# A change to a kernel

A Trainium2 kernel in raw Bass. Each change is traced through the code before it is run; then its result is given, and at the end why.

## The inputs

From the reference program:

~~~python
kernel_name = 'mk_conv_seq_d4_conv_nchw512_r2_7fae48'
~~~

The reference program's inputs, by name, type and shape:

~~~text
x: float32 [4, 256, 32, 32]
L0_conv_Wq: float32 [32, 256]
L0_conv_bq: float32 [32]
L0_conv_Wk: float32 [32, 256]
L0_conv_bk: float32 [32]
L0_conv_Wv: float32 [256, 256]
L0_conv_bv: float32 [256]
L0_conv_gamma: float32 [1]
L1_conv_gn_scale: float32 [256]
L1_conv_gn_bias: float32 [256]
L1_conv_wq: float32 [256, 256]
L1_conv_bq: float32 [256]
L1_conv_wk: float32 [256, 256]
L1_conv_bk: float32 [256]
L1_conv_wv: float32 [256, 256]
L1_conv_bv: float32 [256]
L1_conv_wo: float32 [256, 256]
L1_conv_bo: float32 [256]
L2_conv_ln1_g: float32 [256]
L2_conv_ln1_b: float32 [256]
L2_conv_wq: float32 [256, 256]
L2_conv_wkv: float32 [256, 64]
L2_conv_wo: float32 [256, 256]
L2_conv_ln2_g: float32 [256]
L2_conv_ln2_b: float32 [256]
L2_conv_ff_ln1_g: float32 [256]
L2_conv_ff_ln1_b: float32 [256]
L2_conv_ff_w1: float32 [256, 256]
L2_conv_ff_b1: float32 [256]
L2_conv_ff_ln2_g: float32 [256]
L2_conv_ff_ln2_b: float32 [256]
L2_conv_ff_w2: float32 [256, 256]
L2_conv_ff_b2: float32 [256]
L3_conv_norm_g: float32 [256]
L3_conv_norm_b: float32 [256]
L3_conv_wq: float32 [256, 256]
L3_conv_bq: float32 [256]
L3_conv_wk: float32 [256, 256]
L3_conv_bk: float32 [256]
L3_conv_wv: float32 [256, 256]
L3_conv_bv: float32 [256]
L3_conv_wo: float32 [256, 256]
L3_conv_bo: float32 [256]
~~~

## The kernel

This version passes the check below. Parts that the changes do not touch are left out, as marked.

~~~python
from contextlib import ExitStack
import concourse.bass as bass
from concourse import mybir
F32 = mybir.dt.float32
F32R = mybir.dt.float32r
BF16 = mybir.dt.bfloat16
ALU = mybir.AluOpType
ACT = mybir.ActivationFunctionType
AX_X = mybir.AxisListType.X
P = 128
B, C, N = 4, 256, 1024
CT = C // P
NT = N // P
HALF = 512
NB = N // HALF
TPH = HALF // P
# ... lines 17 to 19 left out
SLOTS = 4
ACC = 3
VECS = ["L0_bv", "L1_g", "L1_b", "L1_bq", "L1_bk", "L1_bv", "L1_bo", "L2_ln1_g", "L2_ln1_b",
# ... lines 23 to 29 stand in the diff
FEED_FORWARD = ("wo", "ln2b", "f1b", "ta", "w1", "f2b", "tg", "w2")
FILLS = ("xt", "xn", "q2", "kv", "vt", "wo", "ta", "w1", "tg", "w2")
LAG = 2
NORM_PIECES = 6
def attention_order(layer):
# ... lines 35 to 41 stand in the diff
            out.append(("s", i + 3))
        if TPH - 1 <= i < NT - 1:
            out.append(("o", 0, i - TPH + 1))
    if layer != "L1":
        out[-2:] = [out[-1], out[-2]]
    last = [("o", 1, i) for i in range(TPH)]
    if layer == "L1":
        last = [("xt", 0), last[0], last[1], ("xn", 0), last[2], ("q2", 0), last[3]]
# ... lines 50 to 53 left out
        hg, ib = blocks[k]
# ... lines 55 to 73 left out
    for k, (hg, ib) in enumerate(blocks):
# ... lines 75 to 100 left out
def ring_units():
    units = []
    last = [-1] * SLOTS
    def add(name, eng, held):
        s = min((s for s in range(SLOTS) if s != ACC or not held), key=lambda s: last[s])
        last[s] = len(units)
        units.append((name, eng, s, (0, 1)))
    def accumulated(name, eng, banks):
        last[ACC] = len(units)
        units.append((name, eng, ACC, banks))
    def attention(l):
        held = False
        for e in attention_order(l):
            held = held or e == ("s", NT - 2)
            if e[0] == "o":
                ct, j0 = divmod(e[2] * TPH, NT)
# ... lines 117 to 125 left out
    for l in ("L1", "L3"):
        if l == "L3":
            held = False
            for e in causal_schedule():
# ... lines 130 to 134 left out
                        accumulated(event_name(e), "act", (0, 1))
                        held = e[1] + 1 < len(causal_blocks())
# ... lines 137 to 144 stand in the diff
    kinds = ("q", "k", "v", "t", "xn", "kv", "ta")
    return [u[0] for u in units if u[0].split(".")[1].rstrip("0123456789") in kinds]
def build(nc, t):
# ... lines 148 to 166 left out
    H_PARTS = 5
# ... lines 168 to 176 left out
    with ExitStack() as ctx:
        def sem(name):
            return ctx.enter_context(nc.semaphore(name))
# ... lines 180 to 189 left out
        def shared(name, shape, at, dtype=F32):
            return place(name, shape, at, dtype)[0]
        def sb(name, shape, dtype=F32):
            tensor, end = place(name, shape, top[0], dtype)
            top[0] = (end + 31) // 32 * 32
            return tensor
        def pair(name, shape, at=None):
            size = 4
            for d in shape[1:]:
                size *= d
            if at is None:
                return sb(f"{name}_hi", shape, F32R), sb(f"{name}_lo", shape, F32R)
            return shared(f"{name}_hi", shape, at, F32R), shared(f"{name}_lo", shape, at + size, F32R)
        KIB = 1024
        r_xin, r_x, r_q, r_k, r_v = region(8), region(8), region(16), region(16), region(16)
# ... lines 205 to 219 stand in the diff
        max_cols = shared("max_cols", [P, 2, TPH, P], r_k + 8 * KIB)
        sums = shared("sums", [P, 2, HALF], r_k + 12 * KIB)
        heads_out = pair("heads_out", [P, HG, N], r_v)
        cprobs = shared("cprobs", [P, 4, 4, HALF], r_t)
        qs = shared("qs", [P, NB, HEADS, HALF], r_t + 32 * KIB, F32R)
# ... lines 225 to 229 left out
        raw_at = [r_t]
        def raw(name, shape):
            tensor, raw_at[0] = place(name, shape, raw_at[0])
            return tensor
        raw_qk0 = raw("raw_qk0", [P, 2, CT, P])
# ... lines 235 to 250 stand in the diff
        wo2, ffw1, ffw2 = pair("wo2", [P, HG, C]), pair("ffw1", [P, CT, C]), pair("ffw2", [P, CT, C])
        bq2, bkv2 = sb("bq2", [P, HG]), sb("bkv2", [P, 1])
        bqk0 = sb("bqk0", [P, 2])
        gamma = sb("gamma", [P, 1])
        ln1_scaled = sb("ln1_scaled", [P, CT])
        vecs = sb("vecs", [P, len(VECS), CT])
        rows = sb("rows", [P, len(ROWS), C])
        consts = sb("consts", [P, 3, P])
        ones = sb("ones", [P, DH])
        half_neg = sb("half_neg", [P, 4])
# ... lines 261 to 266 stand in the diff
        gn_sq, gn_sc, gn_msc, gn_nb = (sb(f"gn_{s}", [P, CT]) for s in ("sq", "sc", "msc", "nb"))
        var_eps, rstd = sb("var_eps", [P, NORMS, 4]), sb("rstd", [P, NORMS, 4])
        ln_stats, ln_mv = sb("ln_stats", [P, NORMS, TPH, 6]), sb("ln_mv", [P, NORMS, TPH, 2])
        part_max = sb("part_max", [P, TPH, 2, 4])
        cmax = sb("cmax", [P, 2, TPH, 4])
# ... lines 272 to 277 left out
        ring = ctx.enter_context(nc.psum_tensor("ring", [P, SLOTS, 2, HALF], F32))
        acc = ring[:, ACC, :, :]
        weights_in = {l: sem(f"weights_in_{l}") for l in ("L0", "L1", "L2", "L3")}
# ... lines 281 to 284 left out
        y_free = sem("y_free")
        ring_filled = sem("ring_filled")
# ... lines 287 to 289 left out
        row_max_ready = sem("row_max_ready")
# ... lines 291 to 293 left out
        h_hi, h_lo = sem("h_hi"), sem("h_lo")
# ... lines 295 to 305 left out
        prep_hi = sem("prep_hi")
# ... lines 307 to 310 left out
        def slot(name):
            return ring[:, where[name][0], :, :]
        def flat(name):
            return slot(name).rearrange("p b n -> p (b n)")
        def wait_read(eng, b, name):
            e = reader[name]
            eng.wait_ge(act_read if e == "act" else dve_read, (b + 1) * total[e] + rank[name])
        def wait_filled(eng, b, name):
            eng.wait_ge(ring_filled, b * U + (number[name] + 1))
        def wait_hi(eng, b, name):
            eng.wait_ge(hi_ready, b * SPLITS + (half_no[name] + 1))
        def vec(name, ct):
            return vecs[:, VECS.index(name), ct:ct + 1]
# ... lines 324 to 328 left out
        ], "L1": [], "L2": [], "L3": []}
        LOADS["L0"].append((bqk0[:, :], t["L0_bqk"]))
        for i in range(2):
# ... lines 332 to 338 stand in the diff
        LOADS["L2"].append((rows[:, :, :], t["rows"].partition_broadcast(P)))
        def wait_loaded(eng, group):
            eng.wait_ge(weights_in[group], 16 * len(LOADS[group]))
        SPLIT = {"L0": [(raw_qk0[:, i, c, :], wqk0, (i, c), 1.0)
                        for i in range(2) for c in range(CT)] + [(raw_v0[:, c, :], wv0, (c,), gamma[:, 0:1])
                                                                  for c in range(CT)], "L2": []}
        for c in range(CT):
            SPLIT["L2"] += [(raw_q2[:, c, :], wq2, (c,), ln1_scaled[:, c:c + 1]),
                            (raw_kv2[:, c, :], wkv2, (c,), vec("L2_ln1_g", c)),
# ... lines 348 to 361 stand in the diff
            x_dram = t["x"].rearrange("b (c p) h w -> b p c (h w)", p=P)
            y_dram = t["out"].rearrange("b (c p) h w -> b p c (h w)", p=P)
            for group, loads in LOADS.items():
                if group == "L3":
# ... lines 366 to 368 left out
            sp.sem_inc(y_free, 1)
            def moves(b):
                for ib in range(NB):
                    sl = slice(ib * HALF, (ib + 1) * HALF)
                    wait_read(sp, b, event_name(("q2", ib)))
                    for a in range(4):
                        for g, src in enumerate((q2[0], q2[0], q2[1])):
                            sp.dma_start(qs[DH * g:DH * (g + 1), ib, a::4, :].bitcast(F32),
                                         src[DH * a:DH * (a + 1), :, sl].bitcast(F32)).then_inc(stack_in[ib][a // 2], 16)
# ... lines 378 to 382 left out
                for ib in range(NB):
                    wait_read(sp, b, f"L3.o{ib}{CT - 1}")
                    sl = slice(ib * HALF, (ib + 1) * HALF)
                    sp.dma_start(y_dram[b][:, :, sl], y[:, :, sl]).then_inc(y_out, 16)
                sp.wait_ge(y_out, b * (16 * NB) + 16 * NB)
                sp.sem_inc(y_free, 1)
            with sp.Fori(0, B - 1) as b:
                wait_read(sp, b, f"L0.o{NB - 1}{CT - 1}")
# ... lines 391 to 423 left out
        def _(pe):
            mm = nc.tensor.matmul
            PASSES = ((0, 0), (0, 1), (1, 0))
            def open_unit(b, name):
                s, banks = where[name]
                before = {}
                for bank in banks:
                    same = [i for i, u in enumerate(units) if u[2] == s and bank in u[3]]
                    earlier = [i for i in same if i < number[name]]
                    i, back = (earlier[-1], 0) if earlier else (same[-1], 1)
                    key = (units[i][1], back)
                    before[key] = max(before.get(key, i), i)
                for (_, back), i in before.items():
                    wait_read(pe, b - back if back else b, units[i][0])
                return slot(name)
            def product(out, terms, first=True, last=True):
                every = [(w[i], m[j]) for w, m in terms for i, j in PASSES]
                for n, (w, m) in enumerate(every):
                    ins = mm(out, w, m, start=first and n == 0, stop=last and n == len(every) - 1)
                return ins
            def output_products(l, out):
                wait_loaded(pe, l)
                for ci in range(CT):
                    for m in range(CT):
                        mm(out[:, ci, 0:C], raws[l, "wv"][:, m, ci * P:(ci + 1) * P], raws[l, "woT"][:, m, :],
# ... lines 449 to 456 stand in the diff
            wait_loaded(pe, "L2")
            out = ring[:, 1, 0, :]
            for hg in range(HG):
                for c in range(CT):
                    mm(out[:, hg:hg + 1], raw_q2[:, c, hg * P:(hg + 1) * P], vec("L2_ln1_b", c),
# ... lines 462 to 471 left out
            def project(b, name, weights, src, sl):
                o = open_unit(b, name)
                for bank, w in enumerate(weights):
                    last = product(o[:, bank, :], [([w(i, c) for i in (0, 1)], [s[:, c, sl] for s in src])
                                                   for c in range(CT)])
                last.then_inc(ring_filled, 1)
            def token_project(b, name, src, w, t0, n=TPH):
                o = open_unit(b, name).rearrange("p b (s c) -> p (b s) c", c=C)
                for i in range(n):
                    sl = slice((t0 + i) * P, (t0 + i + 1) * P)
                    last = product(o[:, i, :], [([s[:, c, sl] for s in src], [u[:, c, :] for u in w])
                                                for c in range(CT)])
                last.then_inc(ring_filled, 1)
            def full_attention(b, l):
                def scores(ti):
                    o = open_unit(b, f"{l}.s{ti}")
                    ts = slice(ti * P, (ti + 1) * P)
                    for hf in range(NB):
                        keys = slice(hf * HALF, (hf + 1) * HALF)
# ... lines 491 to 497 stand in the diff
                    o = open_unit(b, f"{l}.t{ti}").rearrange("p b (s n) -> p (b s) n", n=P)
                    pe.wait_ge(probs_scaled, b * (3 * NT) + FULL_NO[l] * NT + ti + 1)
                    for j in range(NT):
                        last = nc.tensor.transpose(o[:, j, :], probs[:, ti % 2, j * P:(j + 1) * P], ident)
                    last.then_inc(ring_filled, 1)
                def values(ib, quarter):
                    ct, j0 = divmod(quarter * TPH, NT)
                    if j0 == 0:
                        open_unit(b, f"{l}.o{ib}{ct}")
                    last = product(acc[:, ct, :], [([s[:, j, ct * P:(ct + 1) * P] for s in vt],
                                                    [s[:, ib, j, :] for s in probsT])
                                                   for j in range(j0, j0 + TPH)],
# ... lines 510 to 526 stand in the diff
                        _, ib, quarter = e
                        if quarter == 0:
# ... lines 529 to 532 left out
            def token_half(hf):
                return slice(hf * HALF, (hf + 1) * HALF)
            def both(w):
                return [lambda i, c, ms=slice(m * P, (m + 1) * P): w[i][:, c, ms] for m in range(CT)]
            def group_normed(b, l):
# ... lines 538 to 540 left out
                mm(o[:, 0, 0:2 * CT], group_mean, gn_in[:, :, :].rearrange("p c s -> p (c s)"),
                   start=True, stop=True).then_inc(ring_filled, 1)
                pe.wait_ge(h_hi, b * H_PARTS + 2 * n)
# ... lines 544 to 549 left out
                pe.wait_ge(h_lo, b * H_PARTS + 2 * n)
                for m in range(CT):
                    for c in range(CT):
# ... lines 553 to 561 stand in the diff
                if kind not in FILLS:
                    return
                name = event_name(e)
                sl = token_half(hf)
                t0, n = PARTS[hf]
                at = (t0 % TPH) * P
                if kind == "xt":
                    wait_read(pe, b, f"L1.o{hf}{CT - 1}")
# ... lines 570 to 574 left out
                    last.then_inc(ring_filled, 1)
                elif kind in ("xn", "ta", "tg"):
                    if kind == "xn":
                        t0, n = hf * TPH, TPH
                    pe.wait_ge(ln_ready, b * len(ready) + ready.index(e) + 1)
# ... lines 580 to 582 left out
                            last = nc.tensor.transpose(o[:, c, i * P:(i + 1) * P], an[:, t0 + i, c * P:(c + 1) * P],
                                                       ident)
# ... lines 585 to 593 stand in the diff
                    for i in range(TPH):
                        last = nc.tensor.transpose(o[:, 0, i * P:(i + 1) * P],
                                                   an[:, 2 * hf + i // 2, (i % 2) * P:(i % 2 + 1) * P], ident)
                    last.then_inc(ring_filled, 1)
# ... lines 598 to 603 left out
                elif kind == "w2":
# ... lines 605 to 615 left out
                    last.then_inc(ring_filled, 1)
            def causal_layer(b):
                for e in schedule:
# ... lines 619 to 625 left out
                    if e[0] == "max":
                        _, _, ti, _, lo, hi, two = e
# ... lines 628 to 639 left out
                        last.then_inc(ring_filled, 1)
                    elif e[0] == "shift":
# ... lines 642 to 645 left out
                        last.then_inc(ring_filled, 1)
                    elif e[0] == "exp":
# ... lines 648 to 658 left out
                        last.then_inc(ring_filled, 1)
                    else:
# ... lines 661 to 664 left out
                        if jt == 0:
                            open_unit(b, event_name(e))
                            if hg == 0:
                                wait_read(pe, b, f"L2.vt{ib}")
# ... lines 669 to 678 left out
                        if jt == last_jt:
                            last.then_inc(ring_filled, 1)
            with pe.Fori(0, B) as b:
                pe.wait_ge(h_lo, b * H_PARTS + 1)
                for i, name in enumerate(("L0.q", "L0.k")):
# ... lines 684 to 687 left out
                    last.then_inc(ring_filled, 1)
# ... lines 689 to 693 left out
        def _(act):
            A = nc.scalar.activation
            act.wait_ge(prep_vecs, 1)
            for l in SPLIT_ORDER:
                wait_loaded(act, l)
                for src, two, idx, g in SPLIT[l]:
                    A(part(two, 0, idx), src, ACT.Identity, scale=g).then_inc(prep_hi, 1)
# ... lines 701 to 707 stand in the diff
                wait_filled(act, b, name)
                A(dst, flat(name) if src is None else src, ACT.Identity, bias=bias,
                  scale=scale).then_inc(hi_ready, 1)
            def full_attention(b, l):
                def exp(ti):
                    act.wait_ge(row_max_ready, b * (3 * NT) + FULL_NO[l] * NT + ti + 1)
                    if ti >= 2:
                        wait_filled(act, b, f"{l}.t{ti - 2}")
                    A(probs[:, ti % 2, :], flat(f"{l}.s{ti}"), ACT.Exp, bias=neg_max[:, ti:ti + 1],
                      accum_out=row_sum[:, ti:ti + 1]).then_inc(act_read, 1)
                def turned(ti):
                    ts = slice((ti % TPH) * P, (ti % TPH + 1) * P)
# ... lines 720 to 735 stand in the diff
                        exp(ti + 2)
            def pair_hi(b, name, dst, bias):
                wait_filled(act, b, name)
                for m in range(CT):
                    last = A(dst(m), slot(name)[:, m, :], ACT.Identity, bias=bias(m))
                last.then_inc(hi_ready, 1)
            def token_half(hf):
# ... lines 743 to 750 stand in the diff
                for hf in range(NB):
                    for c in range(CT):
                        last = A(h[0][:, c, token_half(hf)], x[:, c, token_half(hf)], ACT.Identity,
# ... lines 754 to 761 stand in the diff
                if kind not in FILLS:
                    return
                name = event_name(e)
                sl = token_half(hf)
                t0, n = PARTS[hf]
                tokens = slice(t0 * P, (t0 + n) * P)
                cols = slice((t0 % TPH) * P, (t0 % TPH + n) * P)
                if kind == "xt":
                    wait_filled(act, b, name)
# ... lines 771 to 777 stand in the diff
                    pair_hi(b, name, lambda m: q2[0][:, m, sl], lambda m: bq2[:, m:m + 1])
                elif kind == "kv":
                    wait_filled(act, b, name)
                    A(an[3 * DH:P, 2 * hf:2 * hf + 2, :].rearrange("p t c -> p (t c)"), slot(name)[3 * DH:P, 0, :],
                      ACT.Identity, bias=bkv2[3 * DH:P, :])
                    hi(b, name, ks[0:3 * DH, sl], slot(name)[0:3 * DH, 0, :], bias=bkv2[0:3 * DH, :])
                elif kind == "tg":
                    wait_filled(act, b, name)
                    for c in range(CT):
                        last = A(gelu[:, c, tokens], slot(name)[:, c, 0:n * P], ACT.Gelu,
                                 scale=vec("L2_f2_g", c), bias=vec("L2_f2_b", c))
# ... lines 789 to 794 left out
            def causal_layer(b):
                for e in schedule:
                    if len(e) == 2 and e[0] != "shift":
                        stage(b, e)
                    elif e[0] == "shift":
                        wait_filled(act, b, event_name(e))
                        nc.scalar.copy(max_rows[:, e[1] % 2, :], slot(event_name(e))[:, 0, :]).then_inc(act_read, 1)
# ... lines 802 to 808 left out
                    elif e[0] == "values" and e[2] == TPH * (blocks[e[1]][1] + 1) - 1:
# ... lines 810 to 813 left out
                        nc.scalar.copy(sums[:, 0:banks, :], acc[:, 0:banks, :]).then_inc(act_read, 1)
            act.wait_ge(x_in, 16)
            nc.scalar.copy(h[0][:, :, :], xin[:, :, :]).then_inc(h_hi, 1)
            with act.Fori(0, B) as b:
# ... lines 818 to 826 left out
                wait_filled(act, b, f"L3.o0{CT - 1}")
                act.wait_ge(x_in, b * 16 + 32)
                nc.scalar.copy(h[0][:, :, :], xin[:, :, :]).then_inc(h_hi, 1)
        @block.vector
        def _(dve):
            steps = [0]
            v = nc.vector
            def then(b, ins):
                steps[0] += 1
                ins.then_inc(dve_step, 1)
                dve.wait_ge(dve_step, b * DVE_STEPS + steps[0])
            def f32(ap):
                return ap.bitcast(F32)
            wait_loaded(dve, "L0")
            for c in range(CT):
                v.tensor_copy(f1b_wide[:, c, :], vec("L2_f1_b", c).broadcast_to([P, P]))
            v.tensor_copy(mask[:, 0, :], ident)
# ... lines 844 to 851 stand in the diff
            count = 0
            for l in SPLIT_ORDER:
                for src, two, idx, g in SPLIT[l]:
                    count += 1
                    dve.wait_ge(prep_hi, count)
                    v.scalar_tensor_tensor(out=part(two, 1, idx), in0=src, scalar=g, in1=f32(part(two, 0, idx)),
                                           op0=ALU.mult, op1=ALU.subtract)
# ... lines 859 to 868 stand in the diff
            v.tensor_copy(bkv2[:, :], o[:, 2:3])
            v.tensor_tensor(rows[:, 2, :], rows[:, 2, :], o[:, C:2 * C], ALU.add).then_inc(prep_done, 1)
# ... lines 871 to 873 left out
            def lo(b, name, dst, hi, src=None, bias=None, signal=True):
                wait_hi(dve, b, name)
                src = flat(name) if src is None else src
                if bias is None:
                    ins = v.tensor_tensor(dst, src, f32(hi), ALU.subtract)
                else:
                    ins = v.scalar_tensor_tensor(out=dst, in0=src, scalar=bias, in1=f32(hi), op0=ALU.add,
                                                 op1=ALU.subtract)
                if signal:
                    ins.then_inc(dve_read, 1)
            def pair_lo(b, name, dst, hi, bias):
                wait_hi(dve, b, name)
                for m in range(CT):
                    ins = v.scalar_tensor_tensor(out=dst(m), in0=slot(name)[:, m, :], scalar=bias(m), in1=f32(hi(m)),
                                                 op0=ALU.add, op1=ALU.subtract)
                ins.then_inc(dve_read, 1)
            def token_half(hf):
                return slice(hf * HALF, (hf + 1) * HALF)
            def queries_lo(b, l, hf):
# ... lines 893 to 908 stand in the diff
                    v.tensor_scalar(probs[:, ti % 2, :], probs[:, ti % 2, :], row_inv[:, ti:ti + 1],
                                    None, ALU.mult).then_inc(probs_scaled, 1)
                def turned(ti):
                    ts = slice((ti % TPH) * P, (ti % TPH + 1) * P)
                    ap = [s[:, ti // TPH, :, ts] for s in probsT]
                    lo(b, f"{l}.t{ti}", ap[1], ap[0], slot(f"{l}.t{ti}").rearrange("p b (s n) -> p (b s) n", n=P))
# ... lines 915 to 920 stand in the diff
                        wait_read(dve, b, f"{l}.o{ib}{ct}")
                        ins = v.bn_stats(gn_stats[:, ct, ib, :], dst[:, ct, sl])
# ... lines 923 to 944 stand in the diff
                    residual(0, 1)
                    turned(NT - 1)
                else:
                    turned(NT - 1)
# ... lines 949 to 958 left out
            def group_normed(b, l, dst):
# ... lines 960 to 968 left out
                v.tensor_tensor(gn_in[:, :, 1], gn_sq[:, :], var, ALU.add).then_inc(gn_in_ready, 1)
                wait_filled(dve, b, f"{l}.gn")
                v.tensor_copy(gn_out[:, :, :].rearrange("p c s -> p (c s)"),
                              slot(f"{l}.gn")[:, 0, 0:2 * CT]).then_inc(dve_read, 1)
# ... lines 973 to 975 left out
                v.scalar_tensor_tensor(out=var_eps[:, r, 0:CT], in0=gsq, scalar=EPS_GN, in1=gn_sq[:, :],
                                       op0=ALU.add, op1=ALU.subtract).then_inc(var_ready, 1)
# ... lines 978 to 980 left out
                v.tensor_tensor(gn_nb[:, :], vecs[:, VECS.index(f"{l}_b"), :], gn_msc[:, :],
                                ALU.subtract).then_inc(gn_coef_ready, 1)
                dve.wait_ge(gn_coef_ready, b * 2 + n)
                for hf in range(NB):
                    sl = token_half(hf)
                    for c in range(CT):
                        ins = v.tensor_scalar(h_full[:, c, sl], x[:, c, sl], gn_sc[:, c:c + 1], gn_nb[:, c:c + 1],
                                              ALU.mult, ALU.add)
                    then(b, ins)
                    dve.wait_ge(h_hi, b * H_PARTS + 2 * n + hf)
# ... lines 991 to 1000 stand in the diff
                for i in range(n):
                    ins = v.bn_stats(ln_stats[:, r, i, :], src[:, t0 + i, :])
                then(b, ins)
# ... lines 1004 to 1007 left out
                v.tensor_scalar(var_eps[:, r, 0:n], ln_mv[:, r, 0:n, 1], EPS_LN, None, ALU.add).then_inc(var_ready, 1)
                if gain is not None:
                    for i in range(n):
                        ins = v.scalar_tensor_tensor(out=dst[:, t0 + i, :], in0=src[:, t0 + i, :],
# ... lines 1012 to 1014 left out
            def norm_end(b, name, src, t0, n, dst, shift=None):
                r = norm_no[name]
                dve.wait_ge(rstd_ready, b * NORMS + r + 1)
                for i in range(n):
# ... lines 1019 to 1021 left out
                    else:
                        ins = v.scalar_tensor_tensor(out=dst[:, t0 + i, :], in0=src[:, t0 + i, :],
# ... lines 1024 to 1028 left out
            def stage(b, e):
                kind, hf = e
                name = event_name(e)
                sl = token_half(hf)
                t0, n = PARTS[hf]
                ts = slice(t0, t0 + n)
# ... lines 1035 to 1038 left out
                if kind == "xt":
                    if hf == 0:
                        v.memset(ks[3 * DH:3 * DH + 2, :].bitcast(F32), 1.0).then_inc(one_rows, 1)
                    wait_read(dve, b, name)
# ... lines 1043 to 1049 stand in the diff
                elif kind == "kv":
                    kv = slot(name)[:, 0, :]
                    wait_hi(dve, b, name)
                    lo(b, name, ks[DH:2 * DH, sl], ks[DH:2 * DH, sl], kv[DH:2 * DH, :], bias=bkv2[DH:2 * DH, :])
# ... lines 1054 to 1057 left out
                elif kind == "wo":
                    wait_filled(dve, b, name)
                    v.tensor_tensor(xs[:, ts, :], tiles, xs[:, ts, :], ALU.add).then_inc(dve_read, 1)
# ... lines 1061 to 1069 left out
                elif kind == "w1":
                    wait_filled(dve, b, name)
                    v.tensor_tensor(an[:, ts, :], tiles, rows[:, 2, :].unsqueeze(1).broadcast_to([P, n, C]),
                                    ALU.add).then_inc(dve_read, 1)
# ... lines 1074 to 1077 left out
                elif kind == "tg":
                    wait_read(dve, b, name)
                    then(b, v.tensor_copy(act2[0][:, :, cols], gelu[:, :, tokens]))
                    v.tensor_tensor(act2[1][:, :, cols], gelu[:, :, tokens], f32(act2[0][:, :, cols]),
                                    ALU.subtract).then_inc(act2_ready, 1)
# ... lines 1083 to 1089 left out
            def causal_layer(b):
                for e in schedule:
                    if len(e) == 2 and e[0] != "shift":
                        stage(b, e)
                    elif e[0] == "max":
# ... lines 1095 to 1101 left out
                        v.tensor_reduce(cols if ti < TPH else parts[:, ch, :], slot(name)[:, :, 0:n], AX_X,
                                        ALU.max, negate=True).then_inc(dve_read, 1)
                        if ch == 1:
                            wait_read(dve, b, name)
                            ins = v.tensor_tensor(cols, parts[:, 0, :], parts[:, 1, :], ALU.min)
                            if i == TPH - 1 and two == 1:
                                then(b, ins)
                        if e == last_max[kk]:
# ... lines 1110 to 1113 left out
                            v.tensor_tensor(max_cols[:, s, :, 1:P:DH], cmax[:, s, :, :], f32(cmax_hi[:, s, :, :]),
                                            ALU.subtract).then_inc(max_ready, 1)
                    elif e[0] == "norm":
                        _, kk, piece = e
                        hg, ib = blocks[kk]
                        sl = token_half(ib)
# ... lines 1120 to 1131 left out
                        else:
# ... lines 1133 to 1136 left out
                            v.tensor_tensor(heads_out[1][:, hg, to], sums[:, 0, cs], f32(heads_out[0][:, hg, to]),
                                            ALU.subtract).then_inc(out_ready, 1)
            def split_input(arrived, nth):
                dve.wait_ge(x_in, arrived)
                dve.wait_ge(h_hi, nth)
                v.tensor_tensor(h[1][:, :, :], xin[:, :, :], f32(h[0][:, :, :]), ALU.subtract).then_inc(h_lo, 1)
# ... lines 1143 to 1154 left out
def kernel(**inputs):
# ... lines 1156 to 1166 left out
        _np.eye(P, dtype=_np.float32),
# ... lines 1168 to 1170 left out
    arrays = {
# ... lines 1172 to 1180 left out
        "L2_wkv": _np.concatenate([i["L2_conv_wkv"][:, :DH]] * 3 + [i["L2_conv_wkv"][:, DH:]], axis=1),
        "L2_wo": i["L2_conv_wo"],
# ... lines 1183 to 1190 stand in the diff
    nc = _bacc.Bacc("TRN2", target_bir_lowering=False, num_devices=1)
    tensors = {n[:-5]: nc.dram_tensor(n, a.shape, _mybir.dt.from_np(a.dtype), kind="ExternalInput").ap()
               for n, a in arrays.items()}
    tensors["out"] = nc.dram_tensor("out_dram", (B, C, 32, 32), _mybir.dt.float32, kind="ExternalOutput").ap()
# ... lines 1195 to 1197 left out
~~~

## The check

Each version is built for the chip and then run in the instruction-level simulator with its race detector on. The run must end, and the outputs must be finite and agree with the reference within bounds. A version can fail by a data race, a semaphore race, a deadlock, NaN or inf, wrong values, a read of memory that it has not written, or a refusal by the build. The simulator fills memory that was never written with NaN and refuses most reads of bytes that still belong to an earlier tile.

## Change 1, to the kernel above

~~~diff
--- before.py
+++ after.py
@@ -23,7 +23,7 @@
         "L2_f1_g", "L2_f1_b", "L2_f2_g", "L2_f2_b", "L2_b2", "L3_g", "L3_b", "L3_bq", "L3_bk",
         "L3_bv", "L3_bo"]
 ROWS = ["ln2_g", "ln2_b", "ff_b1"]
-DVE_STEPS = 101
+DVE_STEPS = 117
 def causal_blocks():
     return [(0, 0), (1, 0), (0, 1), (1, 1)]
 PARTS = [(0, 4), (4, 2), (6, 2)]
@@ -35,7 +35,7 @@
     if layer == "L0":
         out = [("v", 0), ("s", 0), ("s", 1), ("s", 2), ("v", 1)]
     else:
-        out = [("q", 1), ("s", 0), ("s", 1), ("v", 0), ("s", 2), ("v", 1)]
+        out = [("v", 0), ("v", 1), ("s", 0), ("s", 1), ("q", 1), ("v", 2), ("s", 2), ("v", 3)]
     for i in range(NT):
         out.append(("t", i))
         if i + 3 < NT:
@@ -137,8 +137,7 @@
                 else:
                     add(event_name(e), "act" if e[0] in ("xt", "shift", "exp", "tg", "w2") else "dve", held)
         add(f"{l}.gn", "dve", False)
-        for u in ("q0", "k0", "k1"):
-            add(f"{l}.{u}", "dve", False)
+        add(f"{l}.q0", "dve", False)
         attention(l)
     return units
 def split_units(units):
@@ -205,15 +204,16 @@
         r_p, r_t, r_s = region(8), region(64), region(8)
         xin = shared("xin", [P, CT, N], r_xin)
         x = shared("x", [P, CT, N], r_x)
-        h = pair("h", [P, CT, N], r_t)
-        q, k = pair("q", [P, CT, N], r_q), pair("k", [P, CT, N], r_k)
+        h = pair("h", [P, CT, N], r_k)
+        h2 = pair("h2", [P, CT, N], r_t)
+        q = pair("q", [P, CT, N], r_q)
         qs0 = shared("qs0", [P, N], r_q, F32R)
-        ks0 = shared("ks0", [P, N], r_k, F32R)
+        ks0 = shared("ks0", [P, N], r_q + 4 * KIB, F32R)
         vt = pair("vt", [P, NT, C], r_v)
         probs = shared("probs", [P, 2, N], r_p)
         probsT = pair("probsT", [P, NB, NT, HALF], r_t)
         h_full = shared("h_full", [P, CT, N], r_p)
-        y = shared("y", [P, CT, N], r_k + 8 * KIB)
+        y = x
         q2 = pair("q2", [P, HG, N], r_q)
         ks = shared("ks", [P, N], r_k, F32R)
         max_rows = shared("max_rows", [P, 2, HALF], r_k + 4 * KIB, F32R)
@@ -235,16 +235,16 @@
         raw_v0 = raw("raw_v0", [P, CT, C])
         raws = {}
         for l in ("L1", "L3"):
-            for w in ("wqT", "wkT", "wv", "woT"):
+            for w in ("wq", "wk", "wv", "woT"):
                 raws[l, w] = raw(f"raw_{l}_{w}", [P, CT, C])
         raw_q2, raw_kv2 = raw("raw_q2", [P, CT, C]), raw("raw_kv2", [P, CT, P])
         raw_o2, raw_w1, raw_w2 = raw("raw_o2", [P, HG, C]), raw("raw_w1", [P, CT, C]), raw("raw_w2", [P, CT, C])
         f1b_wide = raw("f1b_wide", [P, CT, P])
         wqk0, wv0 = pair("wqk0", [P, 2, CT, P]), pair("wv0", [P, CT, C])
-        wq, wk, wvo, bqs, bvo = {}, {}, {}, {}, {}
+        wq, wvo, bqs, bvo = {}, {}, {}, {}
         for l in ("L1", "L3"):
-            wq[l], wk[l] = pair(f"{l}_wq", [P, CT, C]), pair(f"{l}_wk", [P, CT, C])
-            wvo[l] = pair(f"{l}_wvo", [P, CT, C])
+            wq[l] = pair(f"{l}_wqk", [P, CT, C])
+            wvo[l] = pair(f"{l}_wvo", [P, CT, C + 2])
             bqs[l] = sb(f"{l}_bqs", [P, CT])
             bvo[l] = sb(f"{l}_bvo", [P, CT])
         wq2, wkv2 = pair("wq2", [P, CT, C]), pair("wkv2", [P, CT, P])
@@ -261,6 +261,8 @@
         mask = sb("mask", [P, 2, P], BF16)
         ident, group_mean, causal = consts[:, 0, :], consts[:, 1, :], consts[:, 2, :]
         v2 = sb("v2", [P, NT, DH])
+        key_bias = sb("key_bias", [P, NT])
+        shift_max = sb("shift_max", [P, NT])
         neg_max, row_sum, row_inv = sb("neg_max", [P, NT]), sb("row_sum", [P, NT]), sb("row_inv", [P, NT])
         gn_stats = sb("gn_stats", [P, CT, 2 * NB, 6])
         gn_mv, gn_in, gn_out = sb("gn_mv", [P, CT, 2]), sb("gn_in", [P, CT, 2]), sb("gn_out", [P, CT, 2])
@@ -332,7 +334,7 @@
             LOADS["L0"].append((raw_qk0[:, i, :, :], t["L0_WqkT"][i].rearrange("(c p) o -> p c o", p=P)))
         LOADS["L2"].append((raw_kv2[:, :, :], t["L2_wkv"].rearrange("(c p) o -> p c o", p=P)))
         for l in ("L1", "L3"):
-            for w in ("wv", "woT", "wqT", "wkT"):
+            for w in ("wv", "woT", "wq", "wk"):
                 LOADS[l].append((raws[l, w][:, :, :], t[f"{l}_{w}"].rearrange("(c p) o -> p c o", p=P)))
         for dst, w in ((raw_q2, "wq"), (raw_w1, "w1"), (raw_o2, "wo"), (raw_w2, "w2")):
             LOADS["L2"].append((dst[:, :, :], t[f"L2_{w}"].rearrange("(c p) o -> p c o", p=P)))
@@ -348,14 +350,15 @@
                             (raw_o2[:, c, :], wo2, (c,), 1.0),
                             (raw_w1[:, c, :], ffw1, (c,), vec("L2_f1_g", c)),
                             (raw_w2[:, c, :], ffw2, (c,), 1.0)]
-        for l in ("L1", "L3"):
-            SPLIT[l] = [(raws[l, "wqT"][:, c, :], wq[l], (c,), C ** -0.5) for c in range(CT)]
-            SPLIT[l] += [(raws[l, "wkT"][:, c, :], wk[l], (c,), 1.0) for c in range(CT)]
+        SPLIT["L1"], SPLIT["L3"] = [], []
         def part(two, which, idx):
             ap = two[which]
             return ap[:, idx[0], idx[1], :] if len(idx) == 2 else ap[:, idx[0], :]
         SPLIT_ORDER = ("L0", "L1", "L2", "L3")
         OUTPUT_PRODUCT = {"L1": (1, ACC), "L3": (3, 0)}
+        QK_BANK = {"L1": 0, "L3": 1}
+        def qk_product(l):
+            return ring[:, 2, QK_BANK[l], :].rearrange("p (c o) -> p c o", o=C)
         block = ctx.enter_context(nc.Block())
         @block.sync
         def _(sp):
@@ -449,8 +452,19 @@
                            start=m == 0, stop=m == CT - 1)
                 for co in range(CT):
                     for m in range(CT):
-                        last = mm(out[:, co, C:C + 1], raws[l, "woT"][:, m, co * P:(co + 1) * P],
-                                  vec(f"{l}_bv", m), start=m == 0, stop=m == CT - 1)
+                        mm(out[:, co, C:C + 1], raws[l, "woT"][:, m, co * P:(co + 1) * P],
+                           vec(f"{l}_bv", m), start=m == 0, stop=m == CT - 1)
+                    for m in range(CT):
+                        mm(out[:, co, C + 1:C + 2], raws[l, "wk"][:, m, co * P:(co + 1) * P],
+                           vec(f"{l}_bq", m), start=m == 0, stop=m == CT - 1)
+                    for m in range(CT):
+                        mm(out[:, co, C + 2:C + 3], raws[l, "wq"][:, m, co * P:(co + 1) * P],
+                           vec(f"{l}_bk", m), start=m == 0, stop=m == CT - 1)
+                out = qk_product(l)
+                for ci in range(CT):
+                    for m in range(CT):
+                        last = mm(out[:, ci, :], raws[l, "wq"][:, m, ci * P:(ci + 1) * P], raws[l, "wk"][:, m, :],
+                                  start=m == 0, stop=m == CT - 1)
                 last.then_inc(prep_mm, 1)
             wait_loaded(pe, "L0")
             output_products("L1", acc)
@@ -491,7 +505,7 @@
                         if l == "L0":
                             last = mm(o[:, hf, :], qs0[0:3 * DH, ts], ks0[0:3 * DH, keys], start=True, stop=True)
                         else:
-                            last = product(o[:, hf, :], [([s[:, c, ts] for s in q], [s[:, c, keys] for s in k])
+                            last = product(o[:, hf, :], [([s[:, c, ts] for s in q], [s[:, c, keys] for s in h])
                                                          for c in range(CT)])
                     last.then_inc(ring_filled, 1)
                 def turn(ti):
@@ -510,17 +524,28 @@
                                    first=j0 == 0, last=j0 + TPH == NT)
                     if j0 + TPH == NT:
                         last.then_inc(ring_filled, 1)
+                def keyed_values(i):
+                    o = open_unit(b, f"{l}.v{i}")
+                    for n in range(2):
+                        ts = slice((2 * i + n) * P, (2 * i + n + 1) * P)
+                        last = product(o[:, n, 0:C + 2], [([s[:, c, ts] for s in h], [u[:, c, :] for u in wvo[l]])
+                                                          for c in range(CT)])
+                    last.then_inc(ring_filled, 1)
                 for e in attention_order(l):
                     if e[0] == "s":
                         if e[1] == 0:
-                            wait_read(pe, b, "L0.k" if l == "L0" else f"{l}.k1")
+                            wait_read(pe, b, "L0.k" if l == "L0" else f"{l}.q0")
+                            if l != "L0":
+                                pe.wait_ge(h_lo, b * H_PARTS + 2 * (1 if l == "L1" else 2) + 1)
                         if e[1] == TPH and l != "L0":
                             wait_read(pe, b, f"{l}.q1")
                         scores(e[1])
                     elif e[0] == "q":
                         project(b, f"{l}.q1", both(wq[l]), h, token_half(1))
+                    elif e[0] == "v" and l == "L0":
+                        token_project(b, f"{l}.v{e[1]}", h, wv0, e[1] * TPH)
                     elif e[0] == "v":
-                        token_project(b, f"{l}.v{e[1]}", h, wv0 if l == "L0" else wvo[l], e[1] * TPH)
+                        keyed_values(e[1])
                     elif e[0] == "t":
                         turn(e[1])
                     elif e[0] == "o":
@@ -553,9 +578,6 @@
                         last = mm(o[:, m, :], wq[l][0][:, c, m * P:(m + 1) * P], h[1][:, c, token_half(0)],
                                   start=False, stop=c == CT - 1)
                 last.then_inc(ring_filled, 1)
-                project(b, f"{l}.k0", both(wk[l]), h, token_half(0))
-                pe.wait_ge(h_lo, b * H_PARTS + 2 * n + 1)
-                project(b, f"{l}.k1", both(wk[l]), h, token_half(1))
                 full_attention(b, l)
             def stage(b, e):
                 kind, hf = e
@@ -585,9 +607,9 @@
                     last.then_inc(ring_filled, 1)
                 elif kind == "q2":
                     wait_read(pe, b, f"L2.xn{hf}")
-                    project(b, name, both(wq2), h, sl)
+                    project(b, name, both(wq2), h2, sl)
                 elif kind == "kv":
-                    project(b, name, [lambda i, c: wkv2[i][:, c, :]], h, sl)
+                    project(b, name, [lambda i, c: wkv2[i][:, c, :]], h2, sl)
                 elif kind == "vt":
                     wait_read(pe, b, f"L2.kv{hf}")
                     o = open_unit(b, name)
@@ -701,7 +723,10 @@
                 if l in OUTPUT_PRODUCT:
                     n, slot_no = OUTPUT_PRODUCT[l]
                     act.wait_ge(prep_mm, n)
-                    nc.scalar.copy(wvo[l][0][:, :, :], ring[:, slot_no, :, 0:C]).then_inc(prep_hi, 1)
+                    nc.scalar.copy(wvo[l][0][:, :, 0:C], ring[:, slot_no, :, 0:C]).then_inc(prep_hi, 1)
+                    A(wvo[l][0][:, :, C:C + 2], ring[:, slot_no, :, C + 2:C + 3].broadcast_to([P, CT, 2]), ACT.Identity,
+                      scale=C ** -0.5).then_inc(prep_hi, 1)
+                    A(wq[l][0][:, :, :], qk_product(l), ACT.Identity, scale=C ** -0.5).then_inc(prep_hi, 1)
             act.wait_ge(prep_done, 1)
             nc.scalar.copy(idle_act[:, :], gamma[:, :]).then_inc(act_read, total["act"])
             def hi(b, name, dst, src=None, bias=0.0, scale=1.0):
@@ -720,16 +745,21 @@
                     hi(b, f"{l}.t{ti}", probsT[0][:, ti // TPH, :, ts],
                        slot(f"{l}.t{ti}").rearrange("p b (s n) -> p (b s) n", n=P))
                 def values_hi(i):
-                    hi(b, f"{l}.v{i}", vt[0][:, i * TPH:(i + 1) * TPH, :].rearrange("p t c -> p (t c)"))
+                    if l == "L0":
+                        hi(b, f"{l}.v{i}", vt[0][:, i * TPH:(i + 1) * TPH, :].rearrange("p t c -> p (t c)"))
+                    else:
+                        hi(b, f"{l}.v{i}", vt[0][:, 2 * i:2 * i + 2, :], slot(f"{l}.v{i}")[:, :, 0:C])
+                values_hi(0)
+                if l != "L0":
+                    values_hi(1)
+                exp(0)
+                exp(1)
                 if l == "L0":
-                    values_hi(0)
+                    values_hi(1)
                 else:
                     queries_hi(b, l, 1)
-                exp(0)
-                exp(1)
-                if l != "L0":
-                    values_hi(0)
-                values_hi(1)
+                    values_hi(2)
+                    values_hi(3)
                 for ti in range(NT):
                     turned(ti)
                     if ti + 2 < NT:
@@ -743,8 +773,6 @@
                 return slice(hf * HALF, (hf + 1) * HALF)
             def queries_hi(b, l, hf):
                 pair_hi(b, f"{l}.q{hf}", lambda m: q[0][:, m, token_half(hf)], lambda m: bqs[l][:, m:m + 1])
-            def keys_hi(b, l, hf):
-                pair_hi(b, f"{l}.k{hf}", lambda m: k[0][:, m, token_half(hf)], lambda m: vec(f"{l}_bk", m))
             def group_normed(b, l):
                 n = 1 if l == "L1" else 2
                 act.wait_ge(gn_coef_ready, b * 2 + n)
@@ -754,8 +782,6 @@
                                  scale=gn_sc[:, c:c + 1], bias=gn_nb[:, c:c + 1])
                     last.then_inc(h_hi, 1)
                 queries_hi(b, l, 0)
-                keys_hi(b, l, 0)
-                keys_hi(b, l, 1)
                 full_attention(b, l)
             def stage(b, e):
                 kind, hf = e
@@ -771,7 +797,7 @@
                     nc.scalar.copy(xs[:, hf * TPH:(hf + 1) * TPH, :].rearrange("p t c -> p (t c)"),
                                    flat(name)).then_inc(act_read, 1)
                 elif kind == "xn":
-                    hi(b, name, h[0][:, :, sl], slot(name))
+                    hi(b, name, h2[0][:, :, sl], slot(name))
                 elif kind == "ta":
                     hi(b, name, hn[0][:, :, cols], slot(name)[:, :, 0:n * P])
                 elif kind == "q2":
@@ -844,8 +870,6 @@
             v.tensor_copy(mask[:, 1, :], causal)
             bv0 = vecs[:, VECS.index("L0_bv"), :]
             v.tensor_scalar(bv0, bv0, gamma[:, 0:1], None, ALU.mult)
-            for l in ("L1", "L3"):
-                v.tensor_scalar(bqs[l][:, :], vecs[:, VECS.index(f"{l}_bq"), :], C ** -0.5, None, ALU.mult)
             v.tensor_scalar(ln1_scaled[:, :], vecs[:, VECS.index("L2_ln1_g"), :], DH ** -0.5, None,
                             ALU.mult).then_inc(prep_vecs, 1)
             dve.wait_ge(prep_vecs, 1)
@@ -859,10 +883,18 @@
                 if l in OUTPUT_PRODUCT:
                     count += 1
                     o = ring[:, OUTPUT_PRODUCT[l][1], :, :]
+                    count += 2
                     dve.wait_ge(prep_hi, count)
                     v.tensor_tensor(bvo[l][:, :], o[:, :, C:C + 1].rearrange("p c o -> p (c o)"),
                                     vecs[:, VECS.index(f"{l}_bo"), :], ALU.add)
-                    v.tensor_tensor(wvo[l][1][:, :, :], o[:, :, 0:C], f32(wvo[l][0][:, :, :]), ALU.subtract)
+                    v.tensor_scalar(bqs[l][:, :], o[:, :, C + 1:C + 2].rearrange("p c o -> p (c o)"), C ** -0.5, None,
+                                    ALU.mult)
+                    v.tensor_tensor(wvo[l][1][:, :, 0:C], o[:, :, 0:C], f32(wvo[l][0][:, :, 0:C]), ALU.subtract)
+                    v.scalar_tensor_tensor(out=wvo[l][1][:, :, C:C + 2], in0=o[:, :, C + 2:C + 3].broadcast_to([P, CT, 2]),
+                                           scalar=C ** -0.5, in1=f32(wvo[l][0][:, :, C:C + 2]), op0=ALU.mult,
+                                           op1=ALU.subtract)
+                    v.scalar_tensor_tensor(out=wq[l][1][:, :, :], in0=qk_product(l), scalar=C ** -0.5,
+                                           in1=f32(wq[l][0][:, :, :]), op0=ALU.mult, op1=ALU.subtract)
             dve.wait_ge(prep_mm, 3)
             o = ring[:, 1, 0, :]
             v.tensor_scalar(bq2[:, :], o[:, 0:HG], DH ** -0.5, None, ALU.mult)
@@ -893,16 +925,18 @@
                 sl = token_half(hf)
                 pair_lo(b, f"{l}.q{hf}", lambda m: q[1][:, m, sl], lambda m: q[0][:, m, sl],
                         lambda m: bqs[l][:, m:m + 1])
-            def keys_lo(b, l, hf):
-                sl = token_half(hf)
-                pair_lo(b, f"{l}.k{hf}", lambda m: k[1][:, m, sl], lambda m: k[0][:, m, sl],
-                        lambda m: vec(f"{l}_bk", m))
             def full_attention(b, l, base, bias, dst):
                 first = b * (3 * NT) + FULL_NO[l] * NT
                 def row_max(ti):
                     wait_filled(dve, b, f"{l}.s{ti}")
-                    v.tensor_reduce(neg_max[:, ti:ti + 1], flat(f"{l}.s{ti}"), AX_X, ALU.max,
-                                    negate=True).then_inc(row_max_ready, 1)
+                    if l == "L0":
+                        v.tensor_reduce(neg_max[:, ti:ti + 1], flat(f"{l}.s{ti}"), AX_X, ALU.max,
+                                        negate=True).then_inc(row_max_ready, 1)
+                        return
+                    then(b, v.tensor_reduce(shift_max[:, ti:ti + 1], flat(f"{l}.s{ti}"), AX_X, ALU.max, negate=True))
+                    v.scalar_tensor_tensor(out=neg_max[:, ti:ti + 1], in0=shift_max[:, ti:ti + 1],
+                                           scalar=key_bias[:, ti:ti + 1], in1=key_bias[:, ti:ti + 1],
+                                           op0=ALU.subtract, op1=ALU.add).then_inc(row_max_ready, 1)
                 def scale(ti):
                     wait_read(dve, b, f"{l}.s{ti}")
                     then(b, v.reciprocal(row_inv[:, ti:ti + 1], row_sum[:, ti:ti + 1]))
@@ -915,6 +949,8 @@
                 def residual(ib, ct):
                     sl = slice(ib * HALF, (ib + 1) * HALF)
                     wait_filled(dve, b, f"{l}.o{ib}{ct}")
+                    if l == "L0" and ib == 0 and ct == 0:
+                        dve.wait_ge(y_free, b + 1)
                     v.scalar_tensor_tensor(out=dst[:, ct, sl], in0=acc[:, ct, :], scalar=bias(ct),
                                            in1=base[:, ct, sl], op0=ALU.add, op1=ALU.add).then_inc(dve_read, 1)
                     if l == "L0":
@@ -923,22 +959,32 @@
                         if ib == NB - 1 and ct == CT - 1:
                             then(b, ins)
                 def values_lo(i):
-                    ap = [s[:, i * TPH:(i + 1) * TPH, :].rearrange("p t c -> p (t c)") for s in vt]
-                    lo(b, f"{l}.v{i}", ap[1], ap[0])
+                    if l == "L0":
+                        ap = [s[:, i * TPH:(i + 1) * TPH, :].rearrange("p t c -> p (t c)") for s in vt]
+                        lo(b, f"{l}.v{i}", ap[1], ap[0])
+                        return
+                    o = slot(f"{l}.v{i}")
+                    wait_hi(dve, b, f"{l}.v{i}")
+                    v.tensor_copy(key_bias[:, 2 * i:2 * i + 2], o[:, :, C:C + 1].rearrange("p t o -> p (t o)"))
+                    lo(b, f"{l}.v{i}", vt[1][:, 2 * i:2 * i + 2, :], vt[0][:, 2 * i:2 * i + 2, :], o[:, :, 0:C])
                 if l != "L0":
-                    queries_lo(b, l, 1)
+                    values_lo(0)
+                    values_lo(1)
                 row_max(0)
                 row_max(1)
                 for ti in range(NT):
                     scale(ti)
                     if ti:
                         turned(ti - 1)
+                    elif l == "L0":
+                        values_lo(0)
                     else:
-                        values_lo(0)
+                        queries_lo(b, l, 1)
+                        values_lo(2)
                     if ti + 2 < NT:
                         row_max(ti + 2)
                     if ti == 0:
-                        values_lo(1)
+                        values_lo(1 if l == "L0" else 3)
                     if ti == TPH + 1:
                         residual(0, 0)
                 if l == "L1":
@@ -991,10 +1037,6 @@
                     v.tensor_tensor(h[1][:, :, sl], h_full[:, :, sl], f32(h[0][:, :, sl]),
                                     ALU.subtract).then_inc(h_lo, 1)
                 queries_lo(b, l, 0)
-                if l == "L1":
-                    dve.wait_ge(y_free, b + 1)
-                keys_lo(b, l, 0)
-                keys_lo(b, l, 1)
                 full_attention(b, l, x, lambda ct: bvo[l][:, ct:ct + 1], dst)
             def norm_start(b, name, src, t0, n, dst=None, gain=None):
                 r = norm_no[name]
@@ -1043,7 +1085,7 @@
                     norm_start(b, f"L2.ln1.{hf}", xs, hf * TPH, TPH)
                     norm_end(b, f"L2.ln1.{hf}", xs, hf * TPH, TPH, an)
                 elif kind == "xn":
-                    lo(b, name, h[1][:, :, sl], h[0][:, :, sl], slot(name))
+                    lo(b, name, h2[1][:, :, sl], h2[0][:, :, sl], slot(name))
                 elif kind == "q2":
                     pair_lo(b, name, lambda m: q2[1][:, m, sl], lambda m: q2[0][:, m, sl],
                             lambda m: bq2[:, m:m + 1])
@@ -1183,8 +1225,8 @@
         "L2_w1": i["L2_conv_ff_w1"], "L2_w2": i["L2_conv_ff_w2"],
     }
     for l in ("L1", "L3"):
-        arrays[f"{l}_wqT"] = i[f"{l}_conv_wq"].T
-        arrays[f"{l}_wkT"] = i[f"{l}_conv_wk"].T
+        arrays[f"{l}_wq"] = i[f"{l}_conv_wq"]
+        arrays[f"{l}_wk"] = i[f"{l}_conv_wk"]
         arrays[f"{l}_wv"] = i[f"{l}_conv_wv"]
         arrays[f"{l}_woT"] = i[f"{l}_conv_wo"].T
     arrays = {f"{n}_dram": _np.ascontiguousarray(a) for n, a in arrays.items()}
~~~

### Trace

1. Hunks in order.
- `DVE_STEPS` goes from 101 to 117.
- `attention_order` for L1/L3 becomes v0 v1 s0 s1 q1 v2 s2 v3.
- Ring units k0 and k1 are dropped.
- Buffers: `h` moves to r_k, `h2` is new at r_t, `ks0` moves to r_q+4 KiB, `y = x`, and the `k` pair is gone.
- Weights: raw `wq`/`wk` are loaded untransposed; `wq[l]` now holds a product; `wvo` is C+2 wide. `key_bias` and `shift_max` are new.
- Prep: columns C+1 and C+2, and `qk_product` in slot 2, bank 0 or 1.
- PE: scores use `h` as keys; `keyed_values` is new; h_lo and q0 waits move.
- ACT/DVE: prep adds two ACT ops; value and query order changes; `row_max` is two ops; the `y_free` wait moves to the L0 residual.
- Host arrays are renamed.

2. Is the algebra right? The old `wqT` as stationary gave q = Wq x. Now `raws[wq]` has output rows on partitions, so `mm(raws wq[ci block], raws wk)` gives M = Wq^T Wk with input channel on partitions. As stationary, `project` yields M^T x = Wk^T Wq x. The bias column C+1 is Wk^T bq. Score: h_j·(Wk^T Wq x_i + Wk^T bq), times C^-0.5 on both parts. The missing terms x_i·Wq^T bk and bq·bk are constant along keys, so softmax cancels them. `neg_max = (shift_max - key_bias) + key_bias` is the old row maximum up to rounding, and exp and row_sum use the same number. The values hold.

3. Prep PSUM. Columns 256, 257 and 258 of each bank are separate groups, each closed before the next start clears bits. `qk_product` is 2×256 fp32 = one bank; ci=1 starts after ci=0 ends. Can PE writing L3's product meet a reader of L1's? L1 uses ACC and slot 2 bank 0; L3 uses slot 0 and slot 2 bank 1; L2 uses slot 1. All banks differ. ACT and DVE in one layer: DVE waits for `count` after `+= 1` and `+= 2`, matching ACT's three `prep_hi` increments, and so starts after all ACT reads. While DVE reads L1's banks ACT may go on to L3's, again different banks.

4. Operand legality. `broadcast_to([P, CT, 2])` from [P, CT, 1] has one PSUM tensor input in both the ACT and DVE forms; in1 is SBUF. `o[:, n, 0:C + 2]` is 258 fp32 = 1032 bytes, within a bank. Both columns C and C+1 of `wvo` are filled, hi and lo. `bqs` is written before the instruction carrying `prep_done`, and is read by ACT only in the loop, after that wait.

5. Step count. `then` is added once per `row_max` in L1 and L3: 2×8 = 16, and 101+16 = 117. The removed blocks held no `then`.

6. Orders of hi_ready. Units: q0 v0 v1 (s0 s1) q1 v2 (s2) v3 t0. ACT: queries_hi 0, values_hi 0, 1, exp 0, 1, queries_hi 1, values_hi 2, 3, turned 0. Equal. DVE reads: q0, v0, v1, then at ti=0 q1, v2, v3, and at ti=1 t0. Equal. The lines mapping "v" events to units are left out; names are built from events elsewhere.

7. Deadlock? With four slots in rotation, gn A, q0 B, v0 C, v1 D, s0 A, s1 B, q1 C, v2 D, s2 A, v3 B, t0 C. q1 needs v0 read: values_lo(0) precedes row_max(0). v2 needs v1 read: also early. s2 needs exp(0), which needs row_max(0), and v3 needs exp(1); neither depends on q1. DVE at ti=0: scale(0) after exp(0), queries_lo(1) after ACT's q1, row_max(2) after s2, values_lo(3) after v3. PE reaches v3 with nothing but exp(1) pending. t0 waits q1 read and scale(0). exp(2) comes after turned(0), by which time row_max(2) can run. Middle: s5 and t3 use the unchanged loop. No cycle appears.

8. h_lo counts with H_PARTS 5: L1 half 0 is 5b+2, half 1 is 5b+3, L3 5b+4 and 5b+5. v0 and v1 read tokens 0 to 511, after the 2n wait inside group_normed. s0 reads all keys after `2 * (1 or 2) + 1`. q1, v2 and v3 follow it on PE. s4 waits on q1.

9. key_bias. row_max(2i) and (2i+1) need values_lo(i). Row maxima 0 to 3 follow values_lo 0 and 1; row_max(4), at ti=2, follows v2; row_max(6), at ti=4, follows v3. The Trainium skill (VectorE, the DRAIN warning) says a same-engine scalar read just behind its write is stale without a semaphore or an intervening op; `then` on the reduce supplies a wait on the write itself for `shift_max` and on a later op for `key_bias`.

10. Who overwrites `h` at r_k? L1 writes over L0's h after PE finished L0. L2's memset of `ks` rows covers h[0]: does it meet L1 score reads? On DVE `turned(NT - 1)` comes first, so t7 was filled, and PE's s7 and v3 precede t7. `max_cols` and `sums` come later still. L3's h writes follow gn_coef_ready, after L2's PE reads of ks and SP's reads of max rows; the `sums` reads are earlier on DVE. Next batch's `copy(h[0])` waits L3.o01 filled; that quarter is queued at i=6 and s7 at i=4, so all h readers are finished. DVE's h[1] waits h_hi.

11. `h2` keeps the old r_t bytes with the old xn, q2, kv timing against probsT. `ks0` lies in q[0]'s bytes 4K to 8K: L3's score reads of batch b-1 precede L0.k's fill on PE, and L1's q0 write follows L0's scores.

12. `y = x`: L3's residual is elementwise in place, with equal APs. The next batch's x write is L0's residual, with `dve.wait_ge(y_free, b + 1)`. The initial 1 plus one per finished batch gives b+1 exactly when batch b-1's output landed. SP gets there without DVE's batch b, so no cycle. Other tensors placed at r_x are in left-out lines.

13. Space: two `wk` pairs (2×4 KiB) are removed, and small columns added. Raw staging stays near 30 KiB within r_t's 64.

14. Weighing: no fault was found. The riskiest new access is the L0 residual write over `y = x` while SP may still be sending it, closed by the `y_free` wait; next comes h at r_k against L2's `ks` memset, closed by `turned(NT - 1)`. The forecast is a pass.

Verdict before the run: it passes the check (chance of passing: 83 in 100).

### Result

The version passed the check. It also gave the right result on a Trainium2 chip.

## Why change 1 passed

A near version failed with a data race:

~~~text
PsumBankConflict: PSUM bank conflict (core 0): DVE READ(ring) and the earlier Activation READ(ring) both use PSUM bank 6, partitions 0-31, and nothing orders them: the earlier instruction is Activation instruction #8 and engine DVE is only synchronized with Activation instructions through #7.
Prior Instruction I-3157 : ACT Activation out=[dt.float32r@L1_wvo_hi_103_set+256:[[516, 128], [258, 2], [1, 2]]] in=[dt.float32@ring_set+3330:[[4096, 128], [512, 2], [0, 2]], 0, 0.0625, 0] func=ActivationFunctionType.Identity  update:S[prep_hi]++1
[cut]
~~~

From that version to this one:

~~~diff
--- before.py
+++ after.py
@@ -884,4 +884,5 @@
                     count += 1
                     o = ring[:, OUTPUT_PRODUCT[l][1], :, :]
+                    count += 2
                     dve.wait_ge(prep_hi, count)
                     v.tensor_tensor(bvo[l][:, :], o[:, :, C:C + 1].rearrange("p c o -> p (c o)"),
@@ -890,6 +891,4 @@
                                     ALU.mult)
                     v.tensor_tensor(wvo[l][1][:, :, 0:C], o[:, :, 0:C], f32(wvo[l][0][:, :, 0:C]), ALU.subtract)
-                    count += 2
-                    dve.wait_ge(prep_hi, count)
                     v.scalar_tensor_tensor(out=wvo[l][1][:, :, C:C + 2], in0=o[:, :, C + 2:C + 3].broadcast_to([P, CT, 2]),
                                            scalar=C ** -0.5, in1=f32(wvo[l][0][:, :, C:C + 2]), op0=ALU.mult,
@@ -966,5 +965,5 @@
                         return
                     o = slot(f"{l}.v{i}")
-                    wait_filled(dve, b, f"{l}.v{i}")
+                    wait_hi(dve, b, f"{l}.v{i}")
                     v.tensor_copy(key_bias[:, 2 * i:2 * i + 2], o[:, :, C:C + 1].rearrange("p t o -> p (t o)"))
                     lo(b, f"{l}.v{i}", vt[1][:, 2 * i:2 * i + 2, :], vt[0][:, 2 * i:2 * i + 2, :], o[:, :, 0:C])
~~~

The tightest place is prep, where Activation and DVE both read the `ring` banks holding the weight products. Activation now makes three reads per output product: `copy(wvo...)`, the broadcast `A(wvo...C:C + 2)` and `A(wq...)`. For L1, six L0 splits come first, so these bring `prep_hi` to 7, 8 and 9. DVE runs `count += 1` and `count += 2`, then waits for 9 before `bvo` reads column C.

The near version waited only for 7 there. Its message names Activation #8, reading `ring` at 3330 = 3·1024 + 258: slot ACC, column C+2, bank 6. DVE was synchronized only through #7. The message does not name the DVE instruction; likely it is the `bvo` read.

The second differing line is `wait_hi` before the `key_bias` copy. With `wait_filled`, DVE could read v{i}'s banks while Activation reads them for `vt[0]`. That conflict was not run separately.

The deciding rule is that two engines, even both reading, must be ordered on one bank and quadrant. The message and the Trainium skill's PSUM page both state it. The page reports that such read pairs raise the error and mostly return wrong data on trn2. The near version on a chip: not run.

The trace in hindsight. Step 3 decided it: it puts DVE's wait after all three `prep_hi` increments, the exact order the near version lacked. The other protecting line, `wait_hi` before the `key_bias` copy, was never tested; step 6 compares only the order of hi_ready, and step 9 only readiness of the values.

Step 10 is false in "that quarter is queued at i=6": it is appended there, but for L3 `out[-2:] = [out[-1], out[-2]]` moves it after t7. s7 still comes earlier, so its conclusion stands. Step 2 is loose in "is the old row maximum": `neg_max` is, up to rounding, the negated maximum of the new scores, which lack the terms constant along keys; softmax is unaffected.

Steps 6, 10 and 12 lean partly on left-out lines (the mapping of "v" units, L2's readers, tensors at r_x). The pass, with the right chip result, supports the algebra, the 117 steps and the reuse of r_k and `y = x`.

To carry over. When a change adds a PSUM read on one engine beside another engine's reads of the same bank, recount the semaphore value the second engine waits for against every read of the first, not only the read that produces its data.
